# A change to a kernel

A Trainium2 kernel in raw Bass. Each change is traced through the code before it is run; then its result is given, and at the end why.

## The inputs

The reference program's inputs, by name, type and shape:

~~~text
x: float32 [3125, 64]
src: int32 [103125]
dst: int32 [103125]
edge_attr_3: float32 [103125, 3]
L0_gnn_W: float32 [64, 64]
L0_gnn_c: float32 [1]
L1_gnn_W: float32 [64]
L1_gnn_a: float32 [128]
L2_gnn_Wd1: float32 [3, 64]
L2_gnn_bd1: float32 [64]
L2_gnn_g1: float32 [64]
L2_gnn_b1: float32 [64]
L2_gnn_Wd2: float32 [64, 64]
L2_gnn_bd2: float32 [64]
L2_gnn_g2: float32 [64]
L2_gnn_b2: float32 [64]
L2_gnn_W1: float32 [64, 64]
L2_gnn_W2: float32 [64, 64]
L2_gnn_W3: float32 [64, 64]
L3_gnn_W1_l: float32 [64, 128]
L3_gnn_W1_r: float32 [64, 128]
L3_gnn_b1: float32 [128]
L3_gnn_W3_l: float32 [128, 64]
L3_gnn_W3_r: float32 [128, 64]
L3_gnn_b3: float32 [64]
~~~

## The kernel

This version passes the check below. Parts that the changes do not touch are left out, as marked.

~~~python
from contextlib import ExitStack
import concourse.bass as bass
import numpy as np
from concourse import mybir
P = 128
N = 3125
E = 103125
F = 64
NBK = -(-N // P)
NP = NBK * P
PADN = NP - 1
CT = 4
NCH = -(-E // (2 * CT * P))
NT = 2 * CT * NCH
HT = NT // 2
EP = NT * P
NG = -(-NT // P)
BANK = 512
SPANS = [(k * BANK, min(BANK, NP - k * BANK)) for k in range(-(-NP // BANK))]
# ... lines 20 to 23 left out
AX = mybir.AxisListType
# ... lines 25 to 27 left out
I32 = mybir.dt.int32
def tools(nc, ctx):
# ... lines 30 to 34 left out
    def sb(name, shape, dt=F32):
        return ctx.enter_context(nc.sbuf_tensor(name, shape, dt))
    def ps(name, shape):
        return ctx.enter_context(nc.psum_tensor(name, shape, F32))
    def sem(name, pool_dma=False):
        if pool_dma:
            return nc.alloc_semaphore(name)
        used.append(ctx.enter_context(nc.semaphore(name)))
        return used[-1]
# ... lines 44 to 53 left out
    steps = {}
# ... lines 55 to 63 left out
        then = Count(dve, step)
        V, TS = nc.vector, nc.vector.tensor_scalar
# ... lines 66 to 88 left out
NPW = P // WIN
# ... lines 90 to 95 left out
HI = NITEM // 2
def edge_tables(nc, d, k):
    with ExitStack() as ctx:
        sb, ps, sem = tools(nc, ctx)
# ... lines 100 to 107 left out
        ends = sb("end_rows", [P, 2, P])
# ... lines 109 to 127 left out
        prod = sb("wd1_prod", [F, 10])
        gram = sb("wd1_gram", [P, 10])
        tps = ctx.enter_context(nc.psum_tensor("tps", [P, 2, 4, BANK], F32))
        loaded = sem("ends_loaded")
        dl_loaded = sem("dst_loaded")
        stored = sem("starts_stored")
        ready_f = sem("ends_float")
        turned = sem("ends_turned")
# ... lines 136 to 144 left out
        prods = sem("wd1_prods")
# ... lines 146 to 157 left out
        with nc.Block() as block:
# ... lines 159 to 175 left out
                nc.tensor.matmul(tps[:, 0, 0, 0:2], k["upper"][0:WPART, :], rng[0:WPART, 2:4], start=True, stop=True)
                nc.tensor.matmul(tps[:, 0, 0, 2:3], k["ones"][0:WPART, :], rng[0:WPART, 2:3], start=True,
                                 stop=True).then_inc(started, 1)
# ... lines 179 to 200 left out
                nc.tensor.matmul(tps[:, 1, 1, 0:10], k["ones"][0:F, :], prod[:, :], start=True,
                                 stop=True).then_inc(gram_ready, 1)
            @block.scalar
            def _(act):
                nc.scalar.preload_act_table_set("natural_log_exp_and_others")
                act.wait_ge(formed, 1)
                nc.scalar.activation(form[:, 0, :], form[:, 0, :], ACT.Ln, bias=k["eps"][:, 0:1]).then_inc(lned, 1)
                act.wait_ge(lned, 1)
                nc.scalar.activation(form[:, 3, :], form[:, 0, :], ACT.Exp, scale=-0.5).then_inc(rooted, 1)
            @block.vector
            def _(dve):
# ... lines 212 to 214 left out
                then(V.tensor_copy(ends[:, 0, :], k["ident"][:, 0:1].to_broadcast([P, P])))
                then(V.tensor_copy(ends[:, 1, :], k["ident"][:, P - 1:P].to_broadcast([P, P])))
# ... lines 217 to 263 left out
                both = [tps[:, j, 2:4, 0:HI] for j in range(2)]
# ... lines 265 to 351 left out
def constants(nc, k):
    with ExitStack() as ctx:
        _, _, sem = tools(nc, ctx)
# ... lines 355 to 360 left out
        with nc.Block() as block:
            @block.gpsimd
            def _(pool):
                G = nc.gpsimd
                G.iota(ioi[:, :], pattern=[[1, NP]], base=-SHIFT, channel_multiplier=0).then_inc(io_made, 1)
                G.iota(iop[:, :], pattern=[[1, P]], base=0, channel_multiplier=0).then_inc(io_made, 1)
                G.iota(iob[:, :], pattern=[[1, NITEM]], base=0, channel_multiplier=0).then_inc(io_made, 1)
                G.iota(iot[:, :], pattern=[[P, NG]], base=0, channel_multiplier=1).then_inc(io_made, 1)
                G.iota(iow[:, :], pattern=[[WIN, 2], [WIN * WPART, 2]], base=0, channel_multiplier=WIN).then_inc(io_made, 1)
# ... lines 370 to 374 left out
                def where(name, op, fill, base, pattern, mult):
                    return G.affine_select(out=k[name][:, :], in_=k[name][:, :], compare_op=op, fill=fill, base=base,
                                           pattern=pattern, channel_multiplier=mult)
# ... lines 378 to 380 left out
                where("half_sel", ALU.is_ge, 0.0, 0, [[1, P]], -F).then_inc(made, 1)
# ... lines 382 to 384 left out
            def _(dve):
                dve.wait_ge(io_made, 5)
                nc.vector.tensor_copy(k["iota16"][:, :], ioi[:, :])
                nc.vector.tensor_copy(k["iota_blk"][:, :], iop[:, :])
                nc.vector.tensor_copy(k["iota_item"][:, :], iob[:, :])
                nc.vector.tensor_copy(k["tile_no"][:, :], iot[:, :])
                nc.vector.tensor_copy(k["win_first"][:, :], iow[:, :])
EPS = 1e-15
CLIP = 0.98
LN_EPS = 1e-5
# ... lines 395 to 401 left out
        self.eng, self.sem, self.n, self.at = eng, sem, 0, {}
    def __call__(self, ins, name=None):
        self.mark(ins, name)
        self.eng.wait_ge(self.sem, self.n)
    def mark(self, ins, name=None):
        self.n += 1
        ins.then_inc(self.sem, 1)
        if name:
            self.at[name] = self.n
def over_blocks(eng, body):
    with eng.Fori(0, NBK // 2) as h:
        body(h, 0)
# ... lines 414 to 420 stand in the diff
                                   k["ident"][:, :])
    last.then_inc(last_sem, 1)
def back_blocks(pe, nc, k, psum, cols, width, last_sem):
    for b in range(NBK):
        last = nc.tensor.transpose(psum[:, b // 7, (b % 7) * width:(b % 7 + 1) * width],
                                   cols[0:width, b * P:(b + 1) * P], k["ident"][0:width, 0:width])
    last.then_inc(last_sem, 1)
def norm_sq(nc, then, out, v, sq, name=None):
    then(nc.vector.tensor_tensor(sq[:, :, :], v, v, ALU.mult))
    then(nc.vector.tensor_reduce(out, sq[:, :, :], AX.X, ALU.add), name)
def limit_norm(nc, then, v, nrm, t, lim, c2=None):
# ... lines 432 to 445 left out
    then(nc.vector.scalar_tensor_tensor(out=out, in0=out, scalar=0.5, in1=small, op0=ALU.mult, op1=ALU.subtract))
# ... lines 447 to 449 left out
def layernorm_stats(nc, then, v, sq, m, var, name):
    then(nc.vector.tensor_reduce(m, v, AX.X, ALU.add))
    then(nc.vector.tensor_scalar(m, m, 1 / F, None, ALU.mult))
    then(nc.vector.tensor_tensor(v, v, spread(m), ALU.subtract))
    then(nc.vector.tensor_tensor(sq[:, :, :], v, v, ALU.mult))
    then(nc.vector.tensor_reduce(var, sq[:, :, :], AX.X, ALU.add))
    then(nc.vector.tensor_scalar(var, var, 1 / F, LN_EPS, ALU.mult, ALU.add), name)
def hyperbolic_nodes(nc, d, k):
    with ExitStack() as ctx:
        sb, ps, sem = tools(nc, ctx)
# ... lines 460 to 465 left out
        col = sb("n_col", [P, 14, NBK])
        ss, nr, t1, t2, th, pn, at, small, lnp, lnm, y, nu, by, lim = (col[:, i, :] for i in range(14))
        pt = ps("n_pt", [P, 7, BANK])
        loaded, dsem, asem = sem("l0_loaded"), sem("l0_dve"), sem("l0_act")
        turned, evac, prod, aug_turned, aug_evac = (sem(f"l0_{x}") for x in
# ... lines 471 to 473 left out
        NS = len(SPANS)
        with nc.Block() as block:
            @block.sync
            def _(sp):
                sp.dma_start(c1, d["c"].unsqueeze(0).to_broadcast([P, 1])).then_inc(loaded, 16)
                sp.dma_start(x[:, :, :], d["x"].rearrange("(b p) f -> p b f", p=P)).then_inc(loaded, 16)
                sp.dma_start(W[:, :], d["W0"]).then_inc(loaded, 16)
            steps = {}
# ... lines 482 to 559 left out
            def _(act):
                at_ = steps["dve"]
# ... lines 562 to 589 left out
            def _(pe):
                at_ = steps["dve"]
                def turn(i, nodes, width, turned_):
                    for b in range(4 * i, min(NBK, 4 * i + 4)):
                        last = nc.tensor.transpose(pt[0:width, i, (b % 4) * P:(b % 4 + 1) * P], nodes[:, b, 0:width],
                                                   k["ident"][:, :])
                    last.then_inc(turned_, 1)
# ... lines 597 to 616 left out
def pair_distances(nc, d, k):
    with ExitStack() as ctx:
        sb, ps, sem = tools(nc, ctx)
# ... lines 620 to 637 left out
        lhs_ready, loaded, stored, fixed, penned, leasted = (
            [sem(f"pd_{x}{s}") for s in range(2)]
            for x in ("lhs_ready", "loaded", "stored", "fixed", "penned", "leasted"))
        prods, clipped, raised, lowered, topped = (
            sem(f"pd_{x}") for x in ("prods", "clipped", "raised", "lowered", "topped"))
        top_far, top_turned, top_taken, top_near, top_rooted, diag, row, row_out = (
            sem(f"pd_{x}") for x in ("top_far", "top_turned", "top_taken", "top_near", "top_rooted", "diag", "row",
                                     "row_out"))
        NS = len(SPANS)
# ... lines 647 to 669 left out
            def _(pool):
                def left(h, s):
                    pool.wait_ge(prods, 2 * NS * h)
                    nc.gpsimd.tensor_copy(lhs[:, s, :], k["hT"][0:W66, 1, bass.ds((2 * h + s) * P, P)])\
                      .then_inc(lhs_ready[s], 1)
                over_blocks(pool, left)
# ... lines 676 to 703 left out
                    nc.tensor.matmul(dn[:, b % 2, 0:P], k["ones"][:, :], dg[:, b % 2, :],
                                     start=True, stop=True).then_inc(row, 1)
# ... lines 706 to 780 left out
                V.tensor_scalar(off[:, :], k["ident"][:, :], -1.0, 1.0, ALU.mult, ALU.add).then_inc(not_diag, 1)
                V.tensor_scalar(self_near[:, :], k["ident"][:, :], SELF_NEAR, None, ALU.mult).then_inc(not_diag, 1)
                V.tensor_scalar(far[:, :], k["ident"][:, :], BIG, None, ALU.mult).then_inc(not_diag, 1)
# ... lines 784 to 824 left out
                    V.tensor_scalar(dg[:, b % 2, :], k["ident"][:, :], topc[:, 0, b:b + 1], None,
                                    ALU.mult).then_inc(diag, 1)
def zero_sums(nc, k, acc, rows):
    for i, (a, w) in enumerate(SPANS):
        last = nc.tensor.matmul(acc[0:rows, i, 0:w], k["zeros"][:, 0:rows], k["zeros"][:, 0:w],
                                start=True, stop=False, skip_group_check=True)
# ... lines 831 to 833 left out
        sb, ps, sem = tools(nc, ctx)
# ... lines 835 to 840 left out
        near_loaded, cnt_loaded, zed, exped, val_ready, summed = (
            [sem(f"ns_{x}{s}") for s in range(2)]
            for x in ("near_loaded", "cnt_loaded", "zed", "exped", "val_ready", "summed"))
# ... lines 844 to 847 left out
            def _(sp):
                def load(h, s):
                    rows = bass.ds((2 * h + s) * P, P)
                    sp.wait_ge(zed[s], 2 * h)
                    sp.dma_start(near[:, s, :], d["near"][rows, :]).then_inc(near_loaded[s], 16)
                    for c in range(2):
                        sp.wait_ge(weighed[s][c], h)
                    sp.dma_start(cnt[:, s, :], d["counts"][rows, :]).then_inc(cnt_loaded[s], 16)
                over_blocks(sp, load)
            @block.gpsimd
            def _(pool):
                def body(h, s):
                    pool.wait_ge(summed[s], 2 * h)
                    nc.gpsimd.tensor_copy(val[:, s, :].unsqueeze(1), k["val"][:, bass.ds(2 * h + s, 1), 0:W65])\
                      .then_inc(val_ready[s], 1)
                over_blocks(pool, body)
# ... lines 864 to 899 left out
            def _(pe):
                zero_sums(nc, k, acc, W65)
                over_blocks(pe, lambda h, s: add_weighed(nc, pe, h, s, acc, val, w_, weighed, val_ready, summed))
                nc.tensor.matmul(acc[0:1, 6, BANK - 1:BANK], k["zeros"][:, 0:1], k["zeros"][:, 0:1],
                                 start=False, stop=True, skip_group_check=True).then_inc(done, 1)
# ... lines 905 to 920 left out
        sb, ps, sem = tools(nc, ctx)
        v = sb("eh_v", [P, NBK, F])
        t = sb("eh_t", [P, NBK, F])
        col = sb("eh_col", [P, 7, NBK])
        den, ss, nr, t1, th, t2, zn = (col[:, i, :] for i in range(7))
        pb = ps("eh_pb", [P, 4, BANK])
        back, dsem, asem = sem("eh_back"), sem("eh_dve"), sem("eh_act")
        x = k["x"]
        rc, irc, c2lim = (k["cc"][:, i:i + 1] for i in (1, 2, 3))
        steps = {}
        with nc.Block() as block:
            @block.tensor
            def _(pe):
                back_blocks(pe, nc, k, pb, k["sums"], W65, back)
# ... lines 935 to 978 left out
                act.wait_ge(dsem, at_["var"])
# ... lines 980 to 982 left out
        sb, ps, sem = tools(nc, ctx)
# ... lines 984 to 988 left out
        copied, loaded, compared, reduced, summed, kept = (
            sem(f"te_{x}") for x in ("copied", "loaded", "compared", "reduced", "summed", "kept"))
# ... lines 991 to 1004 left out
            def _(dve):
                dve.wait_ge(loaded, 32)
                nc.vector.tensor_tensor(falls[:, :], prev[:, :], cur[:, :], ALU.is_gt).then_inc(compared, 1)
                dve.wait_ge(compared, 1)
                nc.vector.tensor_reduce(fall[:, :], falls[:, :], AX.X, ALU.add).then_inc(reduced, 1)
                dve.wait_ge(summed, 1)
                nc.vector.tensor_copy(k["unsorted"][:, :], fp[:, 0:1]).then_inc(kept, 1)
            @block.tensor
            def _(pe):
                pe.wait_ge(reduced, 1)
                nc.tensor.matmul(fp[:, 0:1], fall[:, :], k["ones"][:, 0:1], start=True, stop=True).then_inc(summed, 1)
def sort_edges(nc, d, k):
    with ExitStack() as ctx:
        sb, ps, sem = tools(nc, ctx)
# ... lines 1019 to 1023 left out
        base = sb("so_base", [P, NP])
# ... lines 1025 to 1028 left out
        before = sb("so_before", [P, P], F16)
# ... lines 1030 to 1035 left out
        loaded, made, masks_ready, step, shifted = (
            sem(f"so_{x}") for x in ("loaded", "made", "masks_ready", "step", "shifted"))
# ... lines 1038 to 1149 left out
def counts(nc, d, k):
    with ExitStack() as ctx:
        sb, ps, sem = tools(nc, ctx)
# ... lines 1153 to 1166 left out
        drained, stored, halved, half_stored = (
            [sem(f"{x}{s}") for s in range(2)]
            for x in ("banks_drained", "counts_stored", "counts_halved", "halves_stored"))
        with nc.Block() as block:
# ... lines 1171 to 1187 left out
                V.tensor_copy(k["deg"][:, :], acc[:, 0, 0:NBK])
# ... lines 1189 to 1260 left out
            def _(pool):
# ... lines 1262 to 1264 left out
                G.affine_select(out=sel[:, :, :], in_=sel[:, :, :], compare_op=ALU.is_ge, fill=0.0, base=0,
                                pattern=[[P, NPW], [-NPW, P]], channel_multiplier=1).then_inc(sel_made, 1)
                pool.wait_ge(sel_made, 2)
                G.affine_select(out=sel[:, :, :], in_=sel[:, :, :], compare_op=ALU.is_ge, fill=0.0, base=NPW - 1,
                                pattern=[[-P, NPW], [NPW, P]], channel_multiplier=-1).then_inc(sel_made, 1)
# ... lines 1270 to 1275 left out
    act.wait_ge(dsem, at_["var"])
    nc.scalar.sqrt(nr, var).then_inc(asem, 1)
def attention_rows(nc, d, k):
    with ExitStack() as ctx:
        sb, ps, sem = tools(nc, ctx)
# ... lines 1281 to 1288 left out
        loaded, dsem, turned, evac, prod = (sem(f"ar_{x}") for x in ("loaded", "dve", "turned", "evac", "prod"))
        steps = {}
        with nc.Block() as block:
            @block.sync
            def _(sp):
                sp.dma_start(wrow[:, :], d["W1"].unsqueeze(0).to_broadcast([P, F])).then_inc(loaded, 16)
                sp.dma_start(a2row[:, :], d["a1"][F:2 * F].unsqueeze(0).to_broadcast([P, F])).then_inc(loaded, 16)
                sp.dma_start(a1[:, :], d["a1"][0:F].unsqueeze(1)).then_inc(loaded, 16)
# ... lines 1297 to 1310 left out
            def _(pe):
                pe.wait_ge(dsem, steps["dve"]["h"])
                turn_blocks(pe, nc, k, pt, k["val"], F, turned)
                pe.wait_ge(evac, 1)
                for i, (a, w) in enumerate(SPANS):
                    last = nc.tensor.matmul(pt[:, i, 0:w], a1b[:, :], hT[:, a:a + w], start=True, stop=True)
                last.then_inc(prod, 1)
            @block.scalar
            def _(act):
                act.wait_ge(turned, 1)
                for i, (a, w) in enumerate(SPANS):
                    last = nc.scalar.copy(hT[:, a:a + w], pt[0:F, i, 0:w])
                last.then_inc(evac, 1)
                act.wait_ge(prod, 1)
                for i, (a, w) in enumerate(SPANS):
                    nc.scalar.copy(k["toprow"][:, a:a + w], pt[:, i, 0:w])
def score_sums(nc, d, k):
    with ExitStack() as ctx:
        sb, ps, sem = tools(nc, ctx)
# ... lines 1330 to 1334 left out
        loaded, relued, added, exped, val_ready, summed = (
# ... lines 1336 to 1340 left out
        with nc.Block() as block:
            @block.sync
            def _(sp):
                def load(h, s):
                    for c in range(2):
                        sp.wait_ge(weighed[s][c], h)
                    sp.dma_start(cnt[:, s, :], d["counts"][bass.ds((2 * h + s) * P, P), :]).then_inc(loaded[s], 16)
                over_blocks(sp, load)
            @block.gpsimd
            def _(pool):
                def body(h, s):
                    pool.wait_ge(summed[s], 2 * h)
                    nc.gpsimd.tensor_copy(val[:, s, :].unsqueeze(1), k["val"][:, bass.ds(2 * h + s, 1), 0:W65])\
                      .then_inc(val_ready[s], 1)
                over_blocks(pool, body)
            @block.scalar
            def _(act):
                def relu(h, s, c):
# ... lines 1359 to 1361 left out
                    nc.scalar.activation(z[:, s, cs], k["toprow"][:, cs], ACT.Relu, scale=0.8,
                                         bias=k["sdst"][:, 0, bass.ds(2 * h + s, 1)]).then_inc(relued[s], 1)
                def exp(h, s, c):
# ... lines 1365 to 1367 left out
                    nc.scalar.activation(z[:, s, cs], z[:, s, cs], ACT.Exp,
                                         bias=k["sdst"][:, 1, bass.ds(2 * h + s, 1)]).then_inc(exped[s], 1)
# ... lines 1370 to 1382 left out
            def _(dve):
# ... lines 1384 to 1388 left out
                def weigh(h, s, c):
# ... lines 1390 to 1392 left out
                    dve.wait_ge(summed[s], 2 * h)
# ... lines 1394 to 1405 left out
            def _(pe):
                zero_sums(nc, k, acc, W65)
                over_blocks(pe, lambda h, s: add_weighed(nc, pe, h, s, acc, val, w_, weighed, val_ready, summed))
                nc.tensor.matmul(acc[0:1, 6, BANK - 1:BANK], k["zeros"][:, 0:1], k["zeros"][:, 0:1],
                                 start=False, stop=True, skip_group_check=True).then_inc(done, 1)
def end_attention(nc, d, k):
    with ExitStack() as ctx:
        sb, ps, sem = tools(nc, ctx)
        v = sb("ea_v", [P, NBK, F])
        t = sb("ea_t", [P, NBK, F])
        xT = sb("ea_xT", [F, NP])
        w123 = sb("ea_w123", [F, 3 * F])
# ... lines 1418 to 1442 stand in the diff
                    rows = pb[:, g, 0:(hi - lo) * W65].rearrange("p (b f) -> p b f", f=W65)
                    then(nc.vector.tensor_tensor(den[:, lo:hi], rows[:, :, F], k["is_pad"][:, lo:hi], ALU.add))
                    then(nc.vector.reciprocal(den[:, lo:hi], den[:, lo:hi]))
                    then(nc.vector.tensor_tensor(v[:, lo:hi, :], rows[:, :, 0:F],
                                                 den[:, lo:hi].unsqueeze(2).to_broadcast([P, hi - lo, F]), ALU.mult))
                elu(nc, then, lambda: dve.wait_ge(asem, 1), v[:, :, :], t[:, :, :])
                then(nc.vector.tensor_tensor(x[:, :, :], x[:, :, :], v[:, :, :], ALU.add))
                layernorm_stats(nc, then, x[:, :, :], t, t1, t2, "var")
# ... lines 1451 to 1494 stand in the diff
def quarter(h, s):
    block = (h >> 1).with_bounds(min_val=0, max_val=NBK - 1) if not isinstance(h, int) else h >> 1
    first = (h & 1).with_bounds(min_val=0, max_val=1) if not isinstance(h, int) else h & 1
    n = (QT0, QT1)[s]
    return bass.ds(block * P, P), bass.ds(first * (2 * QT0 * P) + s * QT0 * P, n * P), n
def edge_softmax(nc, d, k):
    with ExitStack() as ctx:
        sb, ps, sem = tools(nc, ctx)
        idx = sb("es_idx", [P, 2, 2, CT], I32)
# ... lines 1504 to 1513 left out
        s0 = sb("es_s0", [P, 2, BANK])
        s1 = sb("es_s1", [P, 2, BANK])
# ... lines 1516 to 1525 left out
        idx_ready, stored, pen_loaded, turned3, tops_stored = (
            [sem(f"es_{x}{s}") for s in range(2)]
            for x in ("idx_ready", "stored", "pen_loaded", "turned3_", "tops_stored"))
        gathered = [sem(f"es_gathered{s}", pool_dma=True) for s in range(2)]
# ... lines 1530 to 1541 left out
        pb = ps("en_pb", [P, 2, BANK])
        pv = ps("en_pv", [P, BANK])
        a_loaded = [sem(f"en_a_loaded{s}") for s in range(2)]
        lin_a, geld1, lin_b, sqd, var, lned, rstd, normed, geld2 = (
            sem(f"en_{x}") for x in ("lin_a", "geld1", "lin_b", "sqd", "var", "lned", "rstd", "normed", "geld2"))
        LAST = NCH - 1
        def steps(eng, step):
# ... lines 1549 to 1554 left out
        with nc.Block() as block:
# ... lines 1556 to 1648 left out
                        last = nc.tensor.transpose(w2p[:, t * P:(t + 1) * P], got[:, s, t, 0:4 * F:2], k["ident"][:, :])
# ... lines 1650 to 1652 left out
                        last = nc.tensor.transpose(w3p[:, t * P:(t + 1) * P], got[:, s, t, 1:4 * F:2], k["ident"][:, :])
# ... lines 1654 to 1672 left out
                            last = nc.tensor.transpose(to[:, i, :, :], x[:, s, t * P:(t + 1) * P], k["ident"][:, :])
# ... lines 1674 to 1733 left out
                nc.vector.tensor_copy(id16[:, :], k["ident"][:, :]).then_inc(id_made, 1)
# ... lines 1735 to 1774 left out
            def _(act):
# ... lines 1776 to 1779 left out
                def square(n, s):
                    act.wait_ge(lin_b, n + 1)
                    nc.scalar.activation(sq[:, :], pb[:, s, :], ACT.Square, bias=pc[:, 4:5]).then_inc(sqd, 1)
                def root(n):
                    act.wait_ge(var, n + 1)
# ... lines 1785 to 1799 left out
                def rows_to(h, s):
                    c = 2 * h + s
                    act.wait_ge(stored[s], 16 * 2 * h)
# ... lines 1803 to 1806 left out
                def counts_to(h, s):
# ... lines 1808 to 1812 left out
                    nc.scalar.copy(cout[:, s, 0:n * P], cp[:, 0:n * P]).then_inc(c_copied, 1)
# ... lines 1814 to 1831 left out
                gelu1(1)
                log_and_exp()
                root(0)
                square(1, 1)
                gelu2(0, 0)
                gelu1(2)
                log_and_exp()
                steps(act, step)
                rows_to(NCH // 2, 0)
# ... lines 1841 to 1871 stand in the diff
            def _(sp):
                sp.dma_start(mid[:, :], d["rows"][EP // 2 - 1:EP // 2, :].to_broadcast([P, ROW])).then_inc(loaded, 16)
                sp.dma_start(tops[:, 1:3], d["top_plane"][:, EP // 2 - 2:EP // 2]).then_inc(loaded, 16)
                sp.dma_start(lasts[:, 1:3], d["lg_plane"][:, EP // 2 - 2:EP // 2]).then_inc(loaded, 16)
            @block.vector
            def _(dve):
# ... lines 1878 to 1913 stand in the diff
                then(TT(l2[:, :, :], l2[:, :, :], a[:, :, :], ALU.subtract))
# ... lines 1915 to 1962 stand in the diff
                act.wait_ge(dsem, at_["shifts"])
                nc.scalar.activation(a[:, :, :], a[:, :, :], ACT.Exp).then_inc(asem, 1)
                nc.scalar.activation(b_[:, :, :], b_[:, :, :], ACT.Exp).then_inc(asem, 1)
                act.wait_ge(dsem, at_["var"])
                nc.scalar.sqrt(nr, t2).then_inc(asem, 1)
HID = 2 * F
FIVE = 5
assert NBK % FIVE == 0
def over_fives(eng, body):
    with eng.Fori(0, NBK // FIVE) as h:
        for s in range(FIVE):
# ... lines 1974 to 1984 left out
def sum_neighbours(nc, d, k, tag, val, agg):
    with ExitStack() as ctx:
        sb, ps, sem = tools(nc, ctx)
# ... lines 1988 to 1993 left out
        loaded, turned, copied, summed, taken = (
            [sem(f"{tag}_{x}{s}") for s in range(FIVE)] for x in ("loaded", "turned", "copied", "summed", "taken"))
        rest = agg
        split, two, opened = sem(f"{tag}_split"), sem(f"{tag}_two"), sem(f"{tag}_opened")
        NS = len(SPANS)
# ... lines 1999 to 2004 left out
        with nc.Block() as block:
            @block.scalar
            def _(act):
                def copies(small):
                    def load(h, s):
                        rows = bass.ds((FIVE * h + s) * P, P)
                        act.wait_ge((summed if small else turned)[s], (1 if small else NS) * h)
                        act.sem_inc(opened, 1)
                        act.dma_start((ct16 if small else cnt)[:, s, :],
                                      d["turned" if small else "counts"][rows, :]).then_inc(loaded[s], 16)
                    def copy(h, s):
                        act.wait_ge(summed[s], h)
                        for i, (a, w) in enumerate(SPANS):
                            act.wait_ge(turned[s], NS * h + i + 1)
                            nc.scalar.copy(ct[:, s, a:a + w], tp[:, i % 3, 0:w]).then_inc(copied[s], 1)
# ... lines 2020 to 2032 left out
            def _(pe):
                def turn(h, s):
# ... lines 2035 to 2091 left out
def sage_values(nc, d, k):
    with ExitStack() as ctx:
        sb, ps, sem = tools(nc, ctx)
# ... lines 2095 to 2097 left out
        step, turned = sem("sv_step"), sem("sv_turned")
        steps = {}
# ... lines 2100 to 2106 left out
                then(V.tensor_tensor(high[:, :], high[:, :], k["deg"][:, :], ALU.add))
# ... lines 2108 to 2115 left out
            def _(pe):
                pe.wait_ge(step, steps["dve"]["most"])
                nc.tensor.matmul(row[0:1, 0:P], most[:, 0:1], k["ident"][:, :],
                                 start=True, stop=True).then_inc(turned, 1)
def sage_hidden(nc, d, k):
    with ExitStack() as ctx:
        sb, ps, sem = tools(nc, ctx)
# ... lines 2123 to 2126 left out
        w1 = sb("sh_w1", [2 * F, HID])
        w3 = sb("sh_w3", [HID, 2 * F])
        b1 = sb("sh_b1", [P, HID])
        col = sb("sh_col", [P, 2, NBK])
        ss, nr = (col[:, i, :] for i in range(2))
        pt = ps("sh_pt", [P, 7, BANK])
        loaded, dsem, asem, turned, evac, prod, kept = (
            sem(f"sh_{x}") for x in ("loaded", "dve", "act", "turned", "evac", "prod", "kept"))
        steps = {}
        with nc.Block() as block:
            @block.sync
            def _(sp):
                sp.dma_start(w1[0:F, :], d["W1_l"]).then_inc(loaded, 16)
                sp.dma_start(w1[F:2 * F, :], d["W1_r"]).then_inc(loaded, 16)
                sp.dma_start(w3[:, 0:F], d["W3_l"]).then_inc(loaded, 16)
                sp.dma_start(w3[:, F:2 * F], d["W3_r"]).then_inc(loaded, 16)
                sp.dma_start(b1[:, :], d["sb1"].unsqueeze(0).to_broadcast([P, HID])).then_inc(loaded, 16)
# ... lines 2144 to 2166 left out
            def _(act):
                at_ = steps["dve"]
# ... lines 2169 to 2184 left out
            def _(pe):
                at_ = steps["dve"]
                pe.wait_ge(loaded, 80)
                for r, (rows, w, name) in enumerate(((mxn, w1, "mxn"), (hid, w3, "hid"))):
                    pe.wait_ge(dsem, at_[name])
                    turn_blocks(pe, nc, k, pt, rows, P, turned)
                    pe.wait_ge(evac, r + 1)
# ... lines 2192 to 2194 left out
                    last.then_inc(prod, 1)
def sage_out(nc, d, k):
    with ExitStack() as ctx:
        sb, ps, sem = tools(nc, ctx)
        b3 = sb("so_b3", [P, F])
        t = sb("so_t", [P, NBK, F])
        col = sb("so_col", [P, 3, NBK])
        nr, t1, t2 = (col[:, i, :] for i in range(3))
        loaded, dsem, asem, stored = (sem(f"so_{x}") for x in ("loaded", "dve", "act", "stored"))
        x, agg = k["x"], k["agg"]
        steps = {}
        whole = N // P
        with nc.Block() as block:
            @block.vector
            def _(dve):
# ... lines 2210 to 2218 left out
                dve.wait_ge(asem, 1)
# ... lines 2220 to 2222 left out
            def _(act):
                finish_norm(nc, act, dsem, steps["dve"], asem, nr, t2)
            @block.sync
            def _(sp):
                sp.dma_start(b3[:, :], d["sb3"].unsqueeze(0).to_broadcast([P, F])).then_inc(loaded, 16)
                sp.wait_ge(dsem, steps["dve"]["x"])
                sp.dma_start(d["out"][0:whole * P, :].rearrange("(b p) f -> p b f", p=P),
                             x[:, 0:whole, :]).then_inc(stored, 16)
                sp.dma_start(d["out"][whole * P:N, :], x[0:N - whole * P, whole, :]).then_inc(stored, 16)
                sp.wait_ge(stored, 32)
def graph_net_kernel(nc, d):
    for name, shape, dt in (("near", (NP, NP), F32),
                            ("counts_part", (NP * NPW, PART), F32), ("attrs", (8, EP // 2), F32),
                            ("halves_part", (NP * NPW, PART), BF16), ("turned", (NP, NP), BF16),
                            ("starts", (2, EP // 2 + 1), BF16), ("lg_plane", (P, EP // 2), F32), ("w23", (NP, 2 * F), F32), ("top_plane", (P, EP // 2), F32),
                            ("rows", (EP, ROW), F32), ("src", (EP,), I32), ("dst", (EP + 1,), I32),
                            ("attr8", (8, EP // 2), F32)):
        d[name] = nc.dram_tensor(name, shape, dt, kind="Internal").ap()
    d["counts"] = d["counts_part"].rearrange("(r q) n -> r (q n)", q=NPW)
    d["halves"] = d["halves_part"].rearrange("(r q) n -> r (q n)", q=NPW)
    k = {}
    with ExitStack() as ctx:
        def keep(stack, *what):
            for name, shape, dt in what:
# ... lines 2247 to 2253 stand in the diff
             ("avg", [P, P], F32), ("pc", [P, 5], F32), ("eps", [P, 1], F32))
        with ExitStack() as build:
            keep(build, ("iota16", [P, NP], F16), ("iota_blk", [P, P], F16), ("iota_item", [P, NITEM], F32),
                 ("tile_no", [P, NG], F32))
            constants(nc, k)
            take_edges(nc, d, k)
            sort_edges(nc, d, k)
            keep(build, ("row_key", [P, NITEM], F32), ("col_key", [P, NITEM], F32), ("places", [1, NITEM], I32),
                 ("newest", [1, NBATCH], I32),
                 ("drops", [1, NW], I32))
# ... lines 2264 to 2290 left out
def kernel(**inputs):
# ... lines 2292 to 2294 left out
    src = np.full((EP,), PADN, np.int32)
# ... lines 2296 to 2316 left out
~~~

## The check

Each version is built for the chip and then run in the instruction-level simulator with its race detector on. The run must end, and the outputs must be finite and agree with the reference within bounds. A version can fail by a data race, a semaphore race, a deadlock, NaN or inf, wrong values, a read of memory that it has not written, or a refusal by the build. The simulator fills memory that was never written with NaN and refuses most reads of bytes that still belong to an earlier tile.

## Change 1, to the kernel above

~~~diff
--- before.py
+++ after.py
@@ -414,7 +414,7 @@
         body(h, 1)
     body(NBK // 2, 0)
 def spread(col, w=F):
-    return col.unsqueeze(2).to_broadcast([P, NBK, w])
+    return col.unsqueeze(2).to_broadcast([P, col.shape[1], w])
 def turn_blocks(pe, nc, k, psum, nodes, width, last_sem):
     for b in range(NBK):
         last = nc.tensor.transpose(psum[0:width, b // 4, (b % 4) * P:(b % 4 + 1) * P], nodes[:, b, 0:width],
@@ -1418,25 +1418,75 @@
         w23 = sb("ea_w23", [P, NBK, 2 * F])
         col = sb("ea_col", [P, 4, NBK])
         den, nr, t1, t2 = (col[:, i, :] for i in range(4))
+        ecol = sb("ea_ends_col", [P, 4, NBK])
+        cum, first, e1, e2 = (ecol[:, i, :] for i in range(4))
+        zf = sb("ea_zf", [P, NBK])
+        planei = sb("ea_plane_i", [P, 1], I32)
+        plane = sb("ea_plane", [P, 1])
+        there = sb("ea_there", [P, 1])
         pb = ps("ea_pb", [P, 7, BANK])
-        back, dsem, asem, loaded, turned, evac, prod, kept, stored = (
-            sem(f"ea_{x}") for x in ("back", "dve", "act", "loaded", "turned", "evac", "prod", "kept",
-                                     "stored"))
-        x = k["x"]
+        pe_ = ps("ea_ends_p", [P, BANK])
+        back, dsem, asem, loaded, turned, evac, prod, stored, degs, summed, iotad = (
+            sem(f"ea_{x}") for x in ("back", "dve", "act", "loaded", "turned", "evac", "prod", "stored", "degs",
+                                     "summed", "iotad"))
+        kept = [sem(f"ea_kept_by_{x}") for x in ("scalar", "vector")]
+        x, deg = k["x"], k["deg"]
+        last_, stra, has = (k["ends"][:, i, :] for i in range(3))
+        MID = float(EP // 2)
         steps = {}
-        NROUND = -(-NBK // 14)
+        NS = len(SPANS)
+        blocks_of = lambda i: (4 * i, min(NBK, 4 * i + 4))
+        def keep(i, copy):
+            b0, b1 = blocks_of(i)
+            for q in range(min(2, b1 - b0)):
+                n = len(range(b0 + q, b1, 2))
+                src = pb[:, 2 + 2 * (i % 2):2 + 2 * (i % 2) + n, q * 3 * F:(q + 1) * 3 * F]
+                copy(k["w1x"][:, b0 + q:b1:2, :], src[:, :, 0:F])
+                last = copy(w23[:, b0 + q:b1:2, :].rearrange("p b (f c) -> p b c f", c=2),
+                            src[:, :, F:3 * F].rearrange("p b (c f) -> p b c f", c=2))
+            return last
         with nc.Block() as block:
             @block.sync
             def _(sp):
                 for i, n in enumerate(("W2_1", "W2_2", "W2_3")):
                     sp.dma_start(w123[:, i * F:(i + 1) * F], d[n]).then_inc(loaded, 16)
-                sp.wait_ge(kept, 4 * NROUND)
-                sp.dma_start(d["w23"].rearrange("(b p) f -> p b f", p=P), w23[:, :, :]).then_inc(stored, 16)
-                sp.wait_ge(stored, 16)
+                for i in range(NS):
+                    b0, b1 = blocks_of(i)
+                    sp.wait_ge(kept[i % 2], i // 2 + 1)
+                    sp.dma_start(d["w23"].rearrange("(b p) f -> p b f", p=P)[:, b0:b1, :], w23[:, b0:b1, :])\
+                      .then_inc(stored, 16)
+                sp.wait_ge(stored, 16 * NS)
+            @block.gpsimd
+            def _(pool):
+                nc.gpsimd.iota(planei[:, :], pattern=[[1, 1]], base=0, channel_multiplier=EP // 2).then_inc(iotad, 1)
             @block.vector
             def _(dve):
                 then = Count(dve, dsem)
                 steps["dve"] = then.at
+                V, TT, TS = nc.vector, nc.vector.tensor_tensor, nc.vector.tensor_scalar
+                dve.wait_ge(degs, 1)
+                then(V.memset(zf[:, :], 0.0))
+                then(V.tensor_copy(e2, pe_[:, NBK:2 * NBK]))
+                then(V.tensor_tensor_scan(e1, e2, zf[:, :], 0.0, ALU.add, ALU.add))
+                then(TT(e1, e1, e2, ALU.subtract))
+                then(TT(cum, e1, pe_[:, 0:NBK], ALU.add))
+                then(TS(last_, cum, -1.0, None, ALU.add))
+                then(TS(e1, last_, 0.0, None, ALU.max))
+                then(V.tensor_copy(k["ends_idx"][:, 0:NBK], e1))
+                then(TT(first, cum, deg[:, :], ALU.subtract))
+                then(TS(has, deg[:, :], 1.0, None, ALU.min))
+                then(TS(stra, first, MID, None, ALU.is_lt))
+                then(TS(e2, last_, MID, None, ALU.is_ge))
+                then(TT(stra, stra, e2, ALU.mult))
+                then(TT(stra, stra, has, ALU.mult))
+                then(TT(e2, stra, last_, ALU.mult))
+                then(V.tensor_reduce(there[:, :], e2, AX.X, ALU.add), "there")
+                dve.wait_ge(iotad, 1)
+                then(V.tensor_copy(plane[:, :], planei[:, :]))
+                dve.wait_ge(summed, 1)
+                then(TS(there[:, :], pe_[:, 2 * NBK:2 * NBK + 1], -MID, 0.0, ALU.add, ALU.max))
+                then(TT(plane[:, :], plane[:, :], there[:, :], ALU.add))
+                then(V.tensor_copy(k["ends_idx"][:, NBK:NBK + 1], plane[:, :]))
                 dve.wait_ge(back, 1)
                 for g in range(4):
                     lo, hi = 7 * g, min(NBK, 7 * g + 7)
@@ -1451,44 +1501,58 @@
                 dve.wait_ge(asem, 2)
                 then(nc.vector.reciprocal(t1, nr))
                 then(nc.vector.tensor_tensor(x[:, :, :], x[:, :, :], spread(t1), ALU.mult), "x")
+                for i in range(1, NS, 2):
+                    dve.wait_ge(prod, i + 1)
+                    keep(i, V.tensor_copy).then_inc(kept[1], 1)
             @block.scalar
             def _(act):
                 at_ = steps["dve"]
                 act.wait_ge(dsem, at_["elu"])
                 nc.scalar.activation(t[:, :, :], t[:, :, :], ACT.Exp).then_inc(asem, 1)
                 finish_norm(nc, act, dsem, at_, asem, nr, t2)
-                act.wait_ge(turned, 1)
-                for i, (a, w) in enumerate(SPANS):
-                    last = nc.scalar.copy(xT[:, a:a + w], pb[0:F, i, 0:w])
-                last.then_inc(evac, 1)
-                for r in range(NROUND):
-                    act.wait_ge(prod, r + 1)
-                    for j in range(2):
-                        b0, b1 = 14 * r, min(NBK, 14 * r + 14)
-                        for q in range(2):
-                            n = len(range(b0 + q, b1, 2))
-                            src = pb[:, 0:n, q * 3 * F:(q + 1) * 3 * F]
-                            if j == 0:
-                                last = nc.scalar.copy(k["w1x"][:, b0 + q:b1:2, :], src[:, :, 0:F])
-                            else:
-                                last = nc.scalar.copy(w23[:, b0 + q:b1:2, :].rearrange("p b (f c) -> p b c f", c=2),
-                                                      src[:, :, F:3 * F].rearrange("p b (c f) -> p b c f", c=2))
-                            last.then_inc(kept, 1)
+                def evacuate(i):
+                    a, w = SPANS[i]
+                    act.wait_ge(turned, i + 1)
+                    nc.scalar.copy(xT[:, a:a + w], pb[0:F, i % 2, 0:w]).then_inc(evac, 1)
+                evacuate(0)
+                for i in range(NS):
+                    if i + 1 < NS:
+                        evacuate(i + 1)
+                    if i % 2 == 0:
+                        act.wait_ge(prod, i + 1)
+                        keep(i, nc.scalar.copy).then_inc(kept[0], 1)
             @block.tensor
             def _(pe):
+                nc.tensor.matmul(pe_[:, 0:NBK], k["upper"][:, :], deg[:, :], start=True, stop=True)
+                nc.tensor.matmul(pe_[:, NBK:2 * NBK], k["ones"][:, :], deg[:, :], start=True, stop=True).then_inc(degs, 1)
                 back_blocks(pe, nc, k, pb, k["sums"], W65, back)
+                pe.wait_ge(dsem, steps["dve"]["there"])
+                nc.tensor.matmul(pe_[:, 2 * NBK:2 * NBK + 1], k["ones"][:, :], there[:, :],
+                                 start=True, stop=True).then_inc(summed, 1)
                 pe.wait_ge(dsem, steps["dve"]["x"])
-                turn_blocks(pe, nc, k, pb, x, F, turned)
-                pe.wait_ge(evac, 1)
-                pe.wait_ge(loaded, 48)
-                for r in range(NROUND):
-                    if r:
-                        pe.wait_ge(kept, 4 * r)
-                    for b in range(14 * r, min(NBK, 14 * r + 14)):
-                        i = b - 14 * r
-                        last = nc.tensor.matmul(pb[:, i // 2, (i % 2) * 3 * F:(i % 2 + 1) * 3 * F],
+                def turn(i):
+                    b0, b1 = blocks_of(i)
+                    if i >= 2:
+                        pe.wait_ge(evac, i - 1)
+                    for b in range(b0, b1):
+                        last = nc.tensor.transpose(pb[0:F, i % 2, (b - b0) * P:(b - b0 + 1) * P], x[:, b, :],
+                                                   k["ident"][:, :])
+                    last.then_inc(turned, 1)
+                def product(i):
+                    b0, b1 = blocks_of(i)
+                    pe.wait_ge(evac, i + 1)
+                    if i >= 2:
+                        pe.wait_ge(kept[i % 2], i // 2)
+                    for b in range(b0, b1):
+                        last = nc.tensor.matmul(pb[:, 2 + 2 * (i % 2) + (b - b0) // 2, (b % 2) * 3 * F:(b % 2 + 1) * 3 * F],
                                                 xT[:, b * P:(b + 1) * P], w123[:, :], start=True, stop=True)
                     last.then_inc(prod, 1)
+                turn(0)
+                pe.wait_ge(loaded, 48)
+                for i in range(NS):
+                    if i + 1 < NS:
+                        turn(i + 1)
+                    product(i)
 ROW = 2 * F
 QT0, QT1 = 6, 7
 assert 2 * (QT0 + QT1) == NBK + 1 and NCH >= 4 * NBK
@@ -1841,31 +1905,25 @@
 def end_edges(nc, d, k):
     with ExitStack() as ctx:
         sb, ps, sem = tools(nc, ctx)
-        col = sb("ee_col", [P, 10, NBK])
-        cum, last_, first, stra, has, idf, t1, t2, nr, tot = (col[:, i, :] for i in range(10))
-        idx = sb("ee_idx", [P, NBK], I32)
+        col = sb("ee_col", [P, 3, NBK])
+        t1, t2, nr = (col[:, i, :] for i in range(3))
+        stra, has = (k["ends"][:, i, :] for i in (1, 2))
+        idx, spot = k["ends_idx"][:, 0:NBK], k["ends_idx"][:, NBK:NBK + 1]
         mid = sb("ee_mid", [P, ROW])
         r = sb("ee_r", [P, NBK, ROW])
         l2 = sb("ee_l2", [P, NBK, F])
         a = sb("ee_a", [P, NBK, F])
         b_ = sb("ee_b", [P, NBK, F])
         m = sb("ee_m", [P, NBK, F])
-        zf = sb("ee_zf", [P, NBK])
-        planei = sb("ee_plane_i", [P, 1], I32)
-        plane = sb("ee_plane", [P, 1])
-        there = sb("ee_there", [P, 1])
-        spot = sb("ee_spot", [P, 1], I32)
         tops = sb("ee_tops", [P, 3])
         lasts = sb("ee_lasts", [P, 3])
         diag = sb("ee_diag", [P, 2, F])
         both = sb("ee_both", [P, 2, F])
-        pp = ps("ee_pp", [P, 4, BANK])
-        dsem, asem, loaded, prods, iotad, summed, spread_tops = (
-            sem(f"ee_{x}") for x in ("dve", "act", "loaded", "prods", "iotad", "summed", "spread_tops"))
-        gathered = sem("ee_gathered", pool_dma=True)
+        pp = ps("ee_pp", [P, BANK])
+        dsem, asem, loaded, spread_tops = (sem(f"ee_{x}") for x in ("dve", "act", "loaded", "spread_tops"))
+        gathered = [sem(f"ee_gathered{g}", pool_dma=True) for g in range(NBK // FIVE)]
         top_got = sem("ee_top_got", pool_dma=True)
-        x, w1, deg = k["x"], k["w1x"], k["deg"]
-        MID = float(EP // 2)
+        x, w1 = k["x"], k["w1x"]
         steps = {}
         with nc.Block() as block:
             @block.sync
@@ -1878,36 +1936,13 @@
                 then = Count(dve, dsem)
                 steps["dve"] = then.at
                 V, TT, TS = nc.vector, nc.vector.tensor_tensor, nc.vector.tensor_scalar
-                dve.wait_ge(prods, 1)
-                then(V.memset(zf[:, :], 0.0))
-                then(V.tensor_copy(tot, pp[:, 1, 0:NBK]))
-                then(V.tensor_tensor_scan(t1, tot, zf[:, :], 0.0, ALU.add, ALU.add))
-                then(TT(t1, t1, tot, ALU.subtract))
-                then(TT(cum, t1, pp[:, 0, 0:NBK], ALU.add))
-                then(TS(last_, cum, -1.0, None, ALU.add))
-                then(TS(idf, last_, 0.0, None, ALU.max))
-                then(V.tensor_copy(idx[:, :], idf), "idx")
-                then(TT(first, cum, deg[:, :], ALU.subtract))
-                then(TS(has, deg[:, :], 1.0, None, ALU.min))
-                then(TS(stra, first, MID, None, ALU.is_lt))
-                then(TS(t2, last_, MID, None, ALU.is_ge))
-                then(TT(stra, stra, t2, ALU.mult))
-                then(TT(stra, stra, has, ALU.mult))
-                then(TT(t2, stra, last_, ALU.mult))
-                then(V.tensor_reduce(there[:, :], t2, AX.X, ALU.add), "there")
-                dve.wait_ge(iotad, 1)
-                then(V.tensor_copy(plane[:, :], planei[:, :]))
-                dve.wait_ge(summed, 1)
-                then(TS(there[:, :], pp[:, 2, 0:1], -MID, 0.0, ALU.add, ALU.max))
-                then(TT(plane[:, :], plane[:, :], there[:, :], ALU.add))
-                then(V.tensor_copy(spot[:, :], plane[:, :]), "spot")
                 dve.wait_ge(loaded, 48)
                 dve.wait_ge(top_got, 32)
                 then(TT(tops[:, :], tops[:, :], lasts[:, :], ALU.max))
                 then(TS(diag[:, 0, :], k["ident"][:, F:2 * F], tops[:, 0:1], None, ALU.mult))
                 then(TS(diag[:, 1, :], k["ident"][:, 0:F], tops[:, 2:3], None, ALU.mult), "diag")
                 dve.wait_ge(spread_tops, 1)
-                then(V.tensor_copy(both[:, :, :].rearrange("p a f -> p (a f)"), pp[:, 3, 0:2 * F]))
+                then(V.tensor_copy(both[:, :, :].rearrange("p a f -> p (a f)"), pp[:, 0:2 * F]))
                 m1, m2 = (both[:, i, :].unsqueeze(1).to_broadcast([P, NBK, F]) for i in range(2))
                 then(TT(l2[:, :, :], w1[:, :, :], m2, ALU.add))
                 then(TT(a[:, :, :], w1[:, :, :], m1, ALU.add))
@@ -1915,48 +1950,50 @@
                 then(TS(a[:, :, :], l2[:, :, :], 0.0, -1.0, ALU.max, ALU.mult))
                 then(TS(b_[:, :, :], l2[:, :, :], 0.0, None, ALU.min))
                 then(TT(a[:, :, :], a[:, :, :], spread(stra), ALU.mult), "shifts")
-                dve.wait_ge(gathered, 16 * NBK)
-                s0, s1 = (r[:, :, i * F:(i + 1) * F] for i in range(2))
-                z0, z1 = (mid[:, i * F:(i + 1) * F].unsqueeze(1).to_broadcast([P, NBK, F]) for i in range(2))
                 dve.wait_ge(asem, 2)
                 then(TT(b_[:, :, :], b_[:, :, :], spread(stra), ALU.mult))
-                then(TT(m[:, :, :], s0, a[:, :, :], ALU.mult))
-                then(TT(l2[:, :, :], b_[:, :, :], z0, ALU.mult))
-                then(TT(m[:, :, :], m[:, :, :], l2[:, :, :], ALU.add))
-                then(V.reciprocal(m[:, :, :], m[:, :, :]))
-                then(TT(m[:, :, :], m[:, :, :], spread(has), ALU.mult))
-                then(TT(a[:, :, :], a[:, :, :], s1, ALU.mult))
-                then(TT(b_[:, :, :], b_[:, :, :], z1, ALU.mult))
-                then(TT(a[:, :, :], a[:, :, :], b_[:, :, :], ALU.add))
-                then(TT(a[:, :, :], a[:, :, :], m[:, :, :], ALU.mult))
-                then(TT(x[:, :, :], x[:, :, :], a[:, :, :], ALU.add))
-                layernorm_stats(nc, then, x[:, :, :], a, t1, t2, "var")
+                for g in range(NBK // FIVE):
+                    gs = slice(FIVE * g, FIVE * g + FIVE)
+                    s0, s1 = (r[:, gs, i * F:(i + 1) * F] for i in range(2))
+                    z0, z1 = (mid[:, i * F:(i + 1) * F].unsqueeze(1).to_broadcast([P, FIVE, F]) for i in range(2))
+                    mg, ag, bg, lg_, xg = m[:, gs, :], a[:, gs, :], b_[:, gs, :], l2[:, gs, :], x[:, gs, :]
+                    t1g, t2g = t1[:, gs], t2[:, gs]
+                    then(TT(lg_, bg, z0, ALU.mult))
+                    then(TT(bg, bg, z1, ALU.mult))
+                    dve.wait_ge(gathered[g], 16 * FIVE)
+                    then(TT(mg, s0, ag, ALU.mult))
+                    then(TT(mg, mg, lg_, ALU.add))
+                    then(V.reciprocal(mg, mg))
+                    then(TT(mg, mg, spread(has[:, gs]), ALU.mult))
+                    then(TT(ag, ag, s1, ALU.mult))
+                    then(TT(ag, ag, bg, ALU.add))
+                    then(TT(ag, ag, mg, ALU.mult))
+                    then(TT(xg, xg, ag, ALU.add))
+                    then(V.tensor_reduce(t1g, xg, AX.X, ALU.add))
+                    then(TS(t1g, t1g, 1 / F, None, ALU.mult))
+                    then(TT(xg, xg, spread(t1g), ALU.subtract))
+                    then(TT(ag, xg, xg, ALU.mult))
+                    then(V.tensor_reduce(t2g, ag, AX.X, ALU.add))
+                then(TS(t2, t2, 1 / F, LN_EPS, ALU.mult, ALU.add), "var")
                 dve.wait_ge(asem, 3)
                 then(V.reciprocal(t1, nr))
                 then(TT(x[:, :, :], x[:, :, :], spread(t1), ALU.mult))
             @block.tensor
             def _(pe):
                 at_ = steps["dve"]
-                nc.tensor.matmul(pp[:, 0, 0:NBK], k["upper"][:, :], deg[:, :], start=True, stop=True)
-                nc.tensor.matmul(pp[:, 1, 0:NBK], k["ones"][:, :], deg[:, :], start=True, stop=True).then_inc(prods, 1)
-                pe.wait_ge(dsem, at_["there"])
-                nc.tensor.matmul(pp[:, 2, 0:1], k["ones"][:, :], there[:, :], start=True, stop=True).then_inc(summed, 1)
                 pe.wait_ge(dsem, at_["diag"])
-                nc.tensor.matmul(pp[:, 3, 0:2 * F], k["ones"][:, :], diag[:, :, :].rearrange("p a f -> p (a f)"),
+                nc.tensor.matmul(pp[:, 0:2 * F], k["ones"][:, :], diag[:, :, :].rearrange("p a f -> p (a f)"),
                                  start=True, stop=True).then_inc(spread_tops, 1)
             @block.gpsimd
             def _(pool):
-                nc.gpsimd.iota(planei[:, :], pattern=[[1, 1]], base=0, channel_multiplier=EP // 2).then_inc(iotad, 1)
-                pool.wait_ge(dsem, steps["dve"]["idx"])
+                for got_, plane_ in ((tops, "top_plane"), (lasts, "lg_plane")):
+                    pool.indirect_dma_start(got_[:, 0:1], None,
+                                            d[plane_].rearrange("p (e o) -> (p e) o", o=1),
+                                            bass.IndirectOffsetOnAxis(ap=spot, axis=0)).then_inc(top_got, 16)
                 for b in range(NBK):
                     pool.indirect_dma_start(r[:, b, :], None, d["rows"],
-                                            bass.IndirectOffsetOnAxis(ap=idx[:, b:b + 1], axis=0)).then_inc(gathered, 16)
-                    if b == 4:
-                        pool.wait_ge(dsem, steps["dve"]["spot"])
-                        for got_, plane_ in ((tops, "top_plane"), (lasts, "lg_plane")):
-                            pool.indirect_dma_start(got_[:, 0:1], None,
-                                                    d[plane_].rearrange("p (e o) -> (p e) o", o=1),
-                                                    bass.IndirectOffsetOnAxis(ap=spot[:, 0:1], axis=0)).then_inc(top_got, 16)
+                                            bass.IndirectOffsetOnAxis(ap=idx[:, b:b + 1], axis=0))\
+                        .then_inc(gathered[b // FIVE], 16)
             @block.scalar
             def _(act):
                 at_ = steps["dve"]
@@ -2247,7 +2284,7 @@
                 k[name] = stack.enter_context(nc.sbuf_tensor(name, shape, dt))
         keep(ctx, ("ident", [P, P], F32), ("ones", [P, P], F32), ("upper", [P, P], F32), ("zeros", [P, BANK], F32),
              ("ones16", [P, 2], F16), ("is_pad", [P, NBK], F32), ("half_sel", [2, P], F32),
-             ("win_first", [P, 4], F32),
+             ("win_first", [P, 4], F32), ("ends", [P, 3, NBK], F32), ("ends_idx", [P, NBK + 1], I32),
              ("src_idx", [P, NT + 2 * CT], I32), ("deg", [P, NBK], F32), ("x", [P, NBK, F], F32), ("cc", [P, 5], F32),
              ("unsorted", [1, 1], I32),
              ("many", [1, 1], I32), ("w1x", [P, NBK, F], F32), ("blk1", [8, P], F32), ("blk2", [P, P], F32),
~~~

### Trace

1. The diff, in order.
 - `spread`: middle extent is now `col.shape[1]` instead of `NBK`.
 - `end_attention`, tensors: adds `ecol`, `zf`, `planei`, `plane`, `there`, the PSUM tile `pe_`, the semaphores `degs`, `summed`, `iotad`, and `kept` as a pair.
 - `end_attention`, blocks: SP stores `w23` in 7 parts, Pool gets an iota, and DVE computes the end indices and copies the odd groups. ACT copies the even groups, and PE pipelines turns and products over banks 0-1 and 2-5.
 - `end_edges`: index work removed, `pp` is one bank, `gathered` is five semaphores, and the final arithmetic runs in groups of five blocks.
 - `graph_net_kernel`: persistent `ends` [P,3,25] F32 and `ends_idx` [P,26] I32.

2. Constants. N=3125 gives NBK=25 and NP=3200. SPANS has six spans of 512 and one of 128, so NS=7. `blocks_of(i)` gives 0-4, 4-8, ..., 24-25. NCH=101, NT=808, EP=103424, MID=51712.

3. PSUM space in `end_attention`. `pb` takes 7 banks and `pe_` 1, which makes the 8 banks of a partition. `edge_tables` has `tps` [P,2,4,BANK], all 8, so nothing persistent held PSUM there. No printed `keep` entry is PSUM. It fits.

4. `pe_` as one bank. Two matmuls with `start=True` write columns 0:25 and 25:50. Does the second start destroy the first? The Trainium skill's PSUM page says `first_mm` clears written bits over the bank and leaves data; neither group continues. The third, column 50:51, follows `pe.wait_ge(dsem, steps["dve"]["there"])`. By then DVE has read 25:50 (`tensor_copy(e2, ...)`) and 0:25 (`TT(cum, e1, pe_[:, 0:NBK])`), each counted before "there". DVE touches `pe_` again only after `summed`. No collision. `degs` sits on the second matmul; the TensorE page says matmuls complete in program order, so both have landed.

5. Does the start of the block deadlock? PE: degree products, `back_blocks` (no wait), wait "there". DVE: wait `degs`, reach "there", wait `iotad` (Pool waits on nothing), wait `summed`, then `back`. Every wait has its increment issued without depending on it. ACT waits "elu" and DVE waits `asem` 1 inside `elu`, as before; the names carry the shifted counts.

6. Values moved. `e1` takes the roles of `t1` and `idf`, and `e2` those of `tot` and `t2`. Is `e1` or `e2` overwritten too early? `e2` as totals is last read in `TT(e1, e1, e2, subtract)`; it is then rewritten by `is_ge`. `e1` as prefix is last read for `cum`, then rewritten by the max and cast into `ends_idx`. Correct. Rows of `ends` are `last_`=0, `stra`=1, `has`=2; `end_edges` takes `(1, 2)`. Column 25 of `ends_idx` is the spot. `deg` is written in `counts`, whose `d["counts"]` feeds `score_sums`; that must precede the normalisation here. The call list is left out, but the printed data flow supports that order.

7. Banks before the turns. `back_blocks` fills banks 0-3 (7·65=455 columns). DVE reads them in the `g` loop, before "x". `turn(0)` follows the wait for "x", so bank 0 is free.

8. PE pipeline by hand.
 - turn(0) bank 0; turn(1) bank 1; product(0) waits `evac` 1, banks 2,3.
 - i=1: turn(2) waits `evac` 1, bank 0, whose copy is the first increment. product(1) waits `evac` 2, banks 4,5.
 - i=2: turn(3) waits `evac` 2, bank 1. product(2) waits `evac` 3 and `kept[0]`≥1, banks 2,3.
 - i=3: product(3) waits `kept[1]`≥1, banks 4,5.
 - i=6: no turn; product(6) waits `evac` 7 and `kept[0]`≥3 (groups 0, 2, 4). Block 24 goes to bank 2, columns 0:192.
Each overwrite waits for the reader of that bank.

9. ACT against PE. ACT: evacuate 0, 1, wait `prod` 1, keep 0, evacuate 2, evacuate 3, wait `prod` 3, keep 2. Could evacuate(3) wait on something that needs a later keep? turn(3) comes after product(1), which needs `evac` 2 only. evacuate(5), after keep(2), needs turn(5); that follows product(3), which needs `kept[1]` 1, from DVE after `prod` 2. DVE has passed "x" and waits only on `prod` 2, 4, 6. No cycle.

10. `keep` shapes. For i=1, q=0: n=2, source banks 4:6, columns 0:192, destination blocks 4 and 6. `(b % 2)` equals q because b0 is even. For i=6: `range(1)`, n=1, slice 24:25:2 gives one block, matching bank 2. Largest operand is [P,2,2,64], partitions plus three dims, as the ACT copies had before. Only the last copy increments. Is that enough? The PSUM page states ScalarE and VectorE queues as strict FIFO, and the engine-attached increment fires on completion; `attention_rows` also signals a series of ACT copies by its last. The VectorE page's stale-read warning concerns a consumer on the same engine with no wait. Within this block the consumers are PE and SP, behind semaphores, after a later copy has finished. The suspicion closes.

11. SP stores. Waits: i=0 `kept[0]` 1, i=1 `kept[1]` 1, ..., i=5 `kept[1]` 3, i=6 `kept[0]` 4. Increments: four even, three odd. The shared `stored` is waited only at its full 112, so partial fills from DMAs in flight do not matter. Sources are disjoint block ranges.

12. `end_edges` gathers. Pool no longer waits for indices. Who orders them? They are written in an earlier function's Block, and each write goes through `then`, which makes DVE wait for it. Pool's tables `rows` and `top_plane` are also read by SP at once in the existing block, so earlier completion is already needed. `tops[:, 0:1]` is disjoint from SP's `tops[:, 1:3]`. `top_got` reaches 32 for its two DMAs. `gathered[g]` gets exactly five DMAs, 80, and DVE waits 80, a full count. All five are waited, so none outlives `r`.

13. Group arithmetic. For g=0, slice 0:5: `lg_` = bg·z0 precedes bg·z1, so the first product sees the old `bg`. `mg` is written before being read. Means and squares use `t1[:, 0:5]` and `t2[:, 0:5]`; `spread(t1g)` now gives [P,5,64]. At g=4, slice 20:25. The sum of squares is scaled once over all of `t2` and named "var"; ACT then takes the root and raises `asem` to 3. The formulas equal the removed ones.

14. `pp` in `end_edges` has one matmul of 128 columns and one DVE read after `spread_tops`. `prods`, `iotad` and `summed` vanish with their waits. `at_["idx"]`, `at_["spot"]` and `at_["there"]` have no remaining use in the printed text of this function.

15. `spread` elsewhere: printed callers pass [P,NBK] columns or their groups. A hidden caller with a one-column argument would change, but none is printed.

16. Space: persistent growth is 300+104=404 bytes per partition. The peak total cannot be formed because allocations are left out. Semaphores grow by four in `end_attention` and by four pool ones.

17. Weighing. No fault was found. The riskiest new access is the reuse of product banks 2-5 by two different reading engines; `pe.wait_ge(kept[i % 2], i // 2)` closes it. What remains is the unseen space peak and any hidden `spread` caller. The forecast is a pass.

Verdict before the run: it passes the check (chance of passing: 88 in 100).

### Result

The version passed the check. It also gave the right result on a Trainium2 chip.

## Why change 1 passed

A near version failed with a data race:

~~~text
PsumBankConflict: PSUM bank conflict (core 0): Activation READ(ea_pb) and the earlier DVE READ(ea_pb) both use PSUM bank 2, partitions 0-31, and nothing orders them: the earlier instruction is DVE instruction #3096 and engine Activation is only synchronized with DVE instructions through #3095.
Prior Instruction I-4028 : DVE TensorCopy wait:S[ea_prod]>=1 out=[dt.float32@w1x_set:[[1600, 128], [1, 256]]] in=[dt.float32@ea_pb_set+1024:[[3584, 128], [512, 2], [192, 2], [1, 64]]]  update:S[ea_w1_kept]++1
[cut]
~~~

From that version to this one:

~~~diff
--- before.py
+++ after.py
@@ -1427,7 +1427,8 @@
         pb = ps("ea_pb", [P, 7, BANK])
         pe_ = ps("ea_ends_p", [P, BANK])
-        back, dsem, asem, loaded, turned, evac, prod, kept, w1_kept, stored, degs, summed, iotad = (
-            sem(f"ea_{x}") for x in ("back", "dve", "act", "loaded", "turned", "evac", "prod", "kept", "w1_kept",
-                                     "stored", "degs", "summed", "iotad"))
+        back, dsem, asem, loaded, turned, evac, prod, stored, degs, summed, iotad = (
+            sem(f"ea_{x}") for x in ("back", "dve", "act", "loaded", "turned", "evac", "prod", "stored", "degs",
+                                     "summed", "iotad"))
+        kept = [sem(f"ea_kept_by_{x}") for x in ("scalar", "vector")]
         x, deg = k["x"], k["deg"]
         last_, stra, has = (k["ends"][:, i, :] for i in range(3))
@@ -1436,4 +1437,13 @@
         NS = len(SPANS)
         blocks_of = lambda i: (4 * i, min(NBK, 4 * i + 4))
+        def keep(i, copy):
+            b0, b1 = blocks_of(i)
+            for q in range(min(2, b1 - b0)):
+                n = len(range(b0 + q, b1, 2))
+                src = pb[:, 2 + 2 * (i % 2):2 + 2 * (i % 2) + n, q * 3 * F:(q + 1) * 3 * F]
+                copy(k["w1x"][:, b0 + q:b1:2, :], src[:, :, 0:F])
+                last = copy(w23[:, b0 + q:b1:2, :].rearrange("p b (f c) -> p b c f", c=2),
+                            src[:, :, F:3 * F].rearrange("p b (c f) -> p b c f", c=2))
+            return last
         with nc.Block() as block:
             @block.sync
@@ -1443,5 +1453,5 @@
                 for i in range(NS):
                     b0, b1 = blocks_of(i)
-                    sp.wait_ge(kept, 2 * i + 2)
+                    sp.wait_ge(kept[i % 2], i // 2 + 1)
                     sp.dma_start(d["w23"].rearrange("(b p) f -> p b f", p=P)[:, b0:b1, :], w23[:, b0:b1, :])\
                       .then_inc(stored, 16)
@@ -1492,13 +1502,7 @@
                 then(nc.vector.reciprocal(t1, nr))
                 then(nc.vector.tensor_tensor(x[:, :, :], x[:, :, :], spread(t1), ALU.mult), "x")
-                for i in range(NS):
-                    b0, b1 = blocks_of(i)
+                for i in range(1, NS, 2):
                     dve.wait_ge(prod, i + 1)
-                    if b1 - b0 == 4:
-                        V.tensor_copy(k["w1x"][:, b0:b1, :].rearrange("p (n q) f -> p n q f", q=2),
-                                      pb[:, 2 + 2 * (i % 2):4 + 2 * (i % 2), 0:6 * F]
-                                      .rearrange("p n (q f) -> p n q f", q=2)[:, :, :, 0:F]).then_inc(w1_kept, 1)
-                    else:
-                        V.tensor_copy(k["w1x"][:, b0, :], pb[:, 2 + 2 * (i % 2), 0:F]).then_inc(w1_kept, 1)
+                    keep(i, V.tensor_copy).then_inc(kept[1], 1)
             @block.scalar
             def _(act):
@@ -1511,19 +1515,11 @@
                     act.wait_ge(turned, i + 1)
                     nc.scalar.copy(xT[:, a:a + w], pb[0:F, i % 2, 0:w]).then_inc(evac, 1)
-                def keep(i):
-                    b0, b1 = blocks_of(i)
-                    act.wait_ge(prod, i + 1)
-                    for q in range(2):
-                        n = len(range(b0 + q, b1, 2))
-                        if n:
-                            src = pb[:, 2 + 2 * (i % 2):2 + 2 * (i % 2) + n, q * 3 * F + F:(q + 1) * 3 * F]
-                            last = nc.scalar.copy(w23[:, b0 + q:b1:2, :].rearrange("p b (f c) -> p b c f", c=2),
-                                                  src.rearrange("p b (c f) -> p b c f", c=2))
-                            last.then_inc(kept, 2 if b1 - b0 == 1 else 1)
                 evacuate(0)
                 for i in range(NS):
                     if i + 1 < NS:
                         evacuate(i + 1)
-                    keep(i)
+                    if i % 2 == 0:
+                        act.wait_ge(prod, i + 1)
+                        keep(i, nc.scalar.copy).then_inc(kept[0], 1)
             @block.tensor
             def _(pe):
@@ -1547,6 +1543,5 @@
                     pe.wait_ge(evac, i + 1)
                     if i >= 2:
-                        pe.wait_ge(kept, 2 * (i - 1))
-                        pe.wait_ge(w1_kept, i - 1)
+                        pe.wait_ge(kept[i % 2], i // 2)
                     for b in range(b0, b1):
                         last = nc.tensor.matmul(pb[:, 2 + 2 * (i % 2) + (b - b0) // 2, (b % 2) * 3 * F:(b % 2 + 1) * 3 * F],
~~~

The easiest place to break was the emptying of the product banks, which ACT and DVE now share. The PSUM page of the Trainium skill says that two different engines may not access the same bank and 32-partition quadrant at once, and it includes a ScalarE read against a VectorE read.

In this version the engine follows the parity of the group. The source starts at bank `2 + 2 * (i % 2)`. ACT calls `keep` under `if i % 2 == 0` and reads banks 2 and 3. DVE calls it in `for i in range(1, NS, 2)` and reads banks 4 and 5. DVE's earlier reads of banks 0 to 3 precede "x", which PE awaits before its first `turn` or `product`. `pe.wait_ge(kept[i % 2], i // 2)` holds PE until the bank's own reader is done.

The near version split each group by column instead. After `prod`, DVE copied the `w1x` columns and ACT the `w23` columns of the same banks. The message shows the first group: DVE I-4028 waits `S[ea_prod]>=1` and reads `ea_pb_set+1024`, which is bank 2. The Activation read there is likely the first `w23` copy. The waits on `kept` and `w1_kept` stood on PE, with `kept` also on SP, so they ordered neither reader against the other.

The trace in hindsight. The forecast was right. Step 8 gives the bank map and the PE waits, and steps 1 and 9 give the split of groups between ACT and DVE. The gap is that no step asks whether ACT and DVE could read one bank together. Step 17 closes the reuse of banks 2 to 5 with `pe.wait_ge(kept[i % 2], i // 2)`, which orders PE behind a reader and does nothing between the two readers. Parity keeps the two readers in different banks.

Step 5 (`elu`), step 6 (the call order), step 12 (the tables complete before the block), step 15 (hidden `spread` callers) and step 16 (the space peak) rested partly on left-out lines. The pass settles those doubts for this build and run.

To carry over. When the emptying of PSUM is split between ScalarE and VectorE, list for each bank every engine that reads it and ask what orders those readers against each other. A wait on TensorE before it rewrites the bank does not order two readers of the same contents, and disjoint columns of one bank and quadrant still collide when nothing orders the two readers.
